# A change to a kernel

A Trainium2 kernel in raw Bass. Each change is traced through the code before it is run; then its result is given, and at the end why.

## The inputs

From the reference program:

~~~python
kernel_name = 'mk_seq_preln_d1_jaxref_r4_a7e169'
~~~

The reference program's inputs, by name, type and shape:

~~~text
L0_attn_x: float32 [4, 512, 512]
L0_attn_w_qkv: float32 [512, 1536]
L0_attn_w_out: float32 [512, 512]
L0_attn_ln_scale: float32 [32]
L0_attn_ln_bias: float32 [32]
L0_ffn_gate_weight: float32 [16, 512]
L0_ffn_expert_bias: float32 [16]
L0_ffn_gate_proj: float32 [16, 256, 512]
L0_ffn_up_proj: float32 [16, 256, 512]
L0_ffn_down_proj: float32 [16, 512, 256]
L0_ffn_shared_gate: float32 [256, 512]
L0_ffn_shared_up: float32 [256, 512]
L0_ffn_shared_down: float32 [512, 256]
~~~

## The kernel

This version passes the check below. Parts that the changes do not touch are left out, as marked.

~~~python
from contextlib import ExitStack
import numpy as np
import concourse.bass as bass
from concourse import mybir
F32 = mybir.dt.float32
F16 = mybir.dt.float16
I32 = mybir.dt.int32
ALU = mybir.AluOpType
ACT = mybir.ActivationFunctionType
AX_X = mybir.AxisListType.X
P = 128
B, N, E = 4, 512, 512
H, D = 16, 32
HG = P // D
NG = H // HG
T = B * N
MB = N // P
EC = E // P
NX, TOPK, NGR, GTOP = 16, 4, 4, 2
GSZ = NX // NGR
FF = 256
FC = FF // P
ROUTE_SCALE = 2.5
EPS = 1e-5
TB = T // P
RT = T * TOPK // P + NX
NT = TB + RT
WC = 32
XW = E + WC
XS, WS = 1024.0, 256.0
QS = 64.0
HMAX = 4096.0
NC6 = EC + FC
HC = NC6 // 2
PIECE = HC * E // 2
JB = T // P
NCOL = NX * JB
CH = NCOL // P
NEG = 1.0e30
class Tile:
    def __init__(self, r, lo):
        self.r, self.lo, self.par = r, lo, lo % 2
    def at(self, d=0):
        return self.lo + d if self.r is None else self.r * 2 + (self.lo + d)
    def plus(self, d):
        return Tile(self.r, self.lo + d)
    def uses(self, d=0):
        return self.lo // 2 + 1 + d if self.r is None else self.r + (self.lo // 2 + 1 + d)
    def is_(self, n):
        return self.r is None and self.lo == n
    def below(self, n):
        return self.r is None and self.lo < n
    def shared(self):
        return self.lo < TB
def tile_pairs(eng, lo, hi, step):
    with eng.Fori(0, (hi - lo) // 2) as r:
        step(Tile(r, lo))
        step(Tile(r, lo + 1))
def constants():
# ... lines 60 to 72 left out
    c["tie16"] = np.tile((e[None, :] < e[:, None]).reshape(1, NX * NX), (P, 1))
    g = np.arange(NGR)
    c["tie4"] = np.tile((g[None, :] < g[:, None]).reshape(1, NGR * NGR), (P, 1))
    c["iota"] = np.tile(np.arange(NCOL)[None, :], (P, 1))
# ... lines 77 to 83 left out
def build(nc, x, w_qkv, w_out, ln_scale, ln_bias, gate_w, expert_bias, w_experts, cst, out):
    ctx = ExitStack()
    with ctx:
        sb = lambda n, s, d=F32: ctx.enter_context(nc.sbuf_tensor(n, s, d))
        sem = lambda n: ctx.enter_context(nc.semaphore(n))
        x1_dram = nc.dram_tensor("x1_scratch", [TB, P, E], F32, kind="Internal").ap()
        xn_dram = nc.dram_tensor("xn_scratch", [T + P, XW], I32, kind="Internal").ap()
        w16_dram = nc.dram_tensor("w16_scratch", [(NX + 1) * P, 2, NC6, E], F16, kind="Internal").ap()
        EW = EC * 2 * FF
        arena = sb("arena", [P, (NX + 1) * EW])
        EARLY = 5
        SPLIT = 3
        stage = arena[:, EARLY * EW:EARLY * EW + 2 * HC * E].rearrange("p (j n) -> p j n", j=2)
        halves = arena[:, EARLY * EW + 2 * HC * E:EARLY * EW + 4 * HC * E].bitcast(F16).rearrange(
            "p (j h n) -> p j h n", j=2, h=2)
        top = [(EARLY + SPLIT) * EW]
        def over(shape):
            n = int(np.prod(shape))
            a = arena[:, top[0]:top[0] + n]
            top[0] += n
            assert top[0] <= (NX + 1) * EW
            return a.rearrange("p (a b) -> p a b", a=shape[0]) if len(shape) == 2 else a
        gu = arena[:].bitcast(F16).rearrange("p (e h c n) -> p e h c n", e=NX + 1, h=2, c=EC)
        low = lambda at, n: arena[:, at * EW:at * EW + n]
        split16 = lambda a: a.bitcast(F16).rearrange("p g (h n) -> p h g n", h=2)
        wqkv = low(0, EC * 3 * E).rearrange("p (a b) -> p a b", a=EC)
        attT = [low(3, NG * N).rearrange("p (a b) -> p a b", a=NG), over([NG, N])]
        q16 = [split16(a) for a in attT]
        k16 = [split16(low(4, NG * N).rearrange("p (a b) -> p a b", a=NG)), split16(over([NG, N]))]
        wout = over([EC, E])
        xnT = over([EC, N])
# ... lines 115 to 120 left out
        C = {k: sb("c_" + k, [P, v.shape[1]]) for k, v in cst.items()}
# ... lines 122 to 139 left out
        sa = lambda n, s, d=F32: att.enter_context(nc.sbuf_tensor(n, s, d))
# ... lines 141 to 168 left out
        sm = lambda n, s, d=F32: moe.enter_context(nc.sbuf_tensor(n, s, d))
# ... lines 170 to 183 left out
        bank = [ctx.enter_context(nc.psum_tensor(f"bank{i}", [P, 512], F32)) for i in range(8)]
        quad = lambda bk: bk[:].rearrange("p (c n) -> p c n", c=4)
        oct16 = lambda bk: bk[:].bitcast(F16).rearrange("p (c n) -> p c n", c=8)
        consts_in, wqkv_in, wout_in, experts_in = map(sem, ("consts_in", "wqkv_in", "wout_in", "experts_in"))
        stage_in = [sem("stage_in0"), sem("stage_in1")]
        halves_out = [sem("halves_out0"), sem("halves_out1")]
        hi_done, lo_done, xhi_done, xn16_ready, up_used = map(sem, (
            "hi_done", "lo_done", "xhi_done", "xn16_ready", "up_used"))
        xin_in, xres_in, x1_out, xn2_out = map(sem, ("xin_in", "xres_in", "x1_out", "xn2_out"))
        memset_done = sem("memset_done")
        var1, std1, xn_ready = sem("var1"), sem("std1"), sem("xn_ready")
        xT_ps, xT_sb, q_ps, k_ps, v_ps = map(sem, ("xT_ps", "xT_sb", "q_ps", "k_ps", "v_ps"))
        q_roped, k_roped, centred, squares, hvar, hstd, qkn_ready = map(sem, (
            "q_roped", "k_roped", "centred", "squares", "hvar", "hstd", "qkn_ready"))
        v_sb, qkT_ps, qkT_sb = sem("v_sb"), sem("qkT_ps"), sem("qkT_sb")
        qk_lo, high_written, norm_known, logits_sb = map(sem, ("qk_lo", "high_written", "norm_known", "logits_sb"))
        p4_done = [sem("p4_done_even"), sem("p4_done_odd")]
        scores_ps, sq_done, p4_masked, pv_done, att_done = map(sem, (
            "scores_ps", "sq_done", "p4_masked", "pv_done", "att_done"))
        proj_ps, x1_ready, var2, std2, xn2_ready = map(sem, ("proj_ps", "x1_ready", "var2", "std2", "xn2_ready"))
        x2T_ps, x2T_sb, logits_ps, scores_sig, sel_ready, pos_ps, ab_ready, tab_ps = map(sem, (
            "x2T_ps", "x2T_sb", "logits_ps", "scores_sig", "sel_ready", "pos_ps", "ab_ready", "tab_ps"))
        xn2_lo, places_here, table_added = map(sem, ("xn2_lo", "places_here", "table_added"))
        count_ps, tiles_known, ids_ps, ids_ready = map(sem, (
            "count_ps", "tiles_known", "ids_ps", "ids_ready"))
        weights_ready, weights_out, zeros_out, weights_here = map(sem, (
            "weights_ready", "weights_out", "zeros_out", "weights_here"))
        numbers = sem("numbers")
        xg_in = [sem("xg_in0"), sem("xg_in1")]
        rows_in = [sem("rows_in0"), sem("rows_in1")]
        wd_in = [sem("wd_in0"), sem("wd_in1")]
        added = sem("added")
        gT_ps, gT_sb, gu_ps, silu_done, h_ready, hT_ps, hT_sb, y_ps, y_sb = map(sem, (
            "gT_ps", "gT_sb", "gu_ps", "silu_done", "h_ready", "hT_ps", "hT_sb", "y_ps", "y_sb"))
        x1r_in = [sem("x1r_in0"), sem("x1r_in1")]
        fin_out = [sem("fin_out0"), sem("fin_out1")]
        ident_in = sem("ident_in")
        NCST = len(cst) - 1 + 6
        upto = lambda b, m: b * MB + m + 1
        v_turn = lambda b, m: b * MB + ((3, 1, 2, 4)[m] if b else m + 1)
        bkA, bkB = bank[4], bank[5]
        block = ctx.enter_context(nc.Block())
        FIRST = 11
        def all_tiles(eng, step, routing):
            for t in range(FIRST):
                step(Tile(None, t))
                routing(t)
            tile_pairs(eng, FIRST, TB - 1, step)
            for t in range(TB - 1, TB + 3):
                step(Tile(None, t))
            tile_pairs(eng, TB + 3, NT - 1, step)
            step(Tile(None, NT - 1))
        @block.sync
        def _(sp):
            sp.dma_start(xin[:], x[0]).then_inc(xin_in, 16)
            sp.dma_start(C["ident"][:], cst["ident"]).then_inc(ident_in, 16)
            sp.dma_start(wqkv, w_qkv).then_inc(wqkv_in, 16)
            for k, v in cst.items():
                if k != "ident":
                    sp.dma_start(C[k][:], v).then_inc(consts_in, 16)
            for j in range(HG):
                if j < 2:
                    sp.dma_start(ln_s[64 * j:64 * j + 64, :], ln_scale[64 * j:64 * j + 64, :]).then_inc(consts_in, 16)
                else:
                    sp.dma_start(ln_b[64 * j - 128:64 * j - 64, :], ln_bias[64 * j - 128:64 * j - 64, :]).then_inc(consts_in, 16)
            sp.dma_start(gwT[:], gate_w).then_inc(consts_in, 16)
            sp.dma_start(ebias[:], expert_bias).then_inc(consts_in, 16)
            sp.dma_start(xres[:], x[0]).then_inc(xres_in, 16)
            sp.dma_start(wout, w_out).then_inc(wout_in, 16)
            sp.wait_ge(memset_done, 1)
            zeros = s_p4[:, 0, 0:2, :].rearrange("p j n -> p (j n)")
            sp.dma_start(xn_dram[T:T + P, :], zeros[:, 0:XW].bitcast(I32)).then_inc(weights_out, 16)
            sp.dma_start(out[T:T + P, :], zeros[:, 0:E]).then_inc(zeros_out, 16)
            def load_half(n):
                if n >= 2:
                    sp.wait_ge(lo_done, 2 * (n - 1))
                e, j = divmod(n, 2)
                sp.dma_start(stage[:, j], w_experts[e][:, j]).then_inc(stage_in[j], 16)
            def store_half(n):
                sp.wait_ge(lo_done, 2 * (n + 1))
                e, j = divmod(n, 2)
                sp.dma_start(w16_dram[e * P:e * P + P, :, HC * j:HC * j + HC, :].rearrange("p h c n -> p h (c n)"),
                             halves[:, j]).then_inc(halves_out[j], 16)
            def load_expert(e):
                sp.dma_start(gu[:, bass.ds(e, 1)].rearrange("p a h c n -> p (a h) (c n)"),
                             w16_dram[bass.ds(e * P, P), :, 0:EC, :].rearrange("p h c n -> p h (c n)")
                             ).then_inc(experts_in, 16)
            def store_weights(b):
                sp.wait_ge(weights_ready, b + 1)
                sp.dma_start(xn_dram[N * b:N * b + N, E:XW].rearrange("(m p) e -> p m e", p=P),
                             wrow[:].bitcast(I32)).then_inc(weights_out, 16)
            def load_rows(t):
                k = t.par
                if not t.below(2):
                    sp.wait_ge(gT_ps, t.at(-1))
                sp.dma_start(xg[:, k, 0:E], xn_dram[bass.ds(t.at() * P, P), 0:E]).then_inc(rows_in[k], 16)
            NH = 2 * (NX + 1)
            load_half(0)
            load_half(1)
            def halves_of(b, lo, hi):
                for n in range(2 * MB * b + lo, 2 * MB * b + hi):
                    store_half(n)
                    load_half(n + 2)
# ... lines 287 to 320 left out
            def load_residual(t):
                sp.dma_start(x1r[:, t.par], x1_dram[bass.ds(t.at(), 1)].rearrange("m p e -> p (m e)")
                             ).then_inc(x1r_in[t.par], 16)
            def store_result(t):
                sp.wait_ge(y_sb, t.at(1))
                sp.dma_start(out[bass.ds(t.at() * P, P), :], yy[:, t.par]).then_inc(fin_out[t.par], 16)
            def load_down(t):
                k = t.par
                if not t.below(2):
                    sp.wait_ge(y_ps, t.at(-1))
                e = 0 if t.shared() else sp.value_load(expert_id[0:1, bass.ds(t.at(-TB), 1)], min_val=0, max_val=NX)
                sp.dma_start(wd[:, k].rearrange("p h c n -> p h (c n)"),
                             w16_dram[bass.ds(e * P, P), :, EC:NC6, :].rearrange("p h c n -> p h (c n)")
                             ).then_inc(wd_in[k], 16)
            def shared_step(t):
                if t.r is not None or t.lo < TB - 2:
                    load_rows(t.plus(2))
                if not t.below(3):
                    store_result(t.plus(-3))
                    load_residual(t.plus(-1))
            def shared_and_expert(t):
                shared_step(t)
                load_expert(t.at(EARLY + SPLIT - 1))
# ... lines 344 to 351 left out
            APART = NX - EARLY - SPLIT
# ... lines 353 to 373 left out
        def _(pe):
            pe.wait_ge(ident_in, 16)
            def transposed_rows(b, src, ready, m, done, bk):
                pe.wait_ge(ready, upto(b, m))
                for c in range(EC):
                    mm = pe.transpose(quad(bk)[:, c], src[:, m, c * P:c * P + P], ident)
                mm.then_inc(done, 1)
            def first_T(b, m, bk):
                transposed_rows(b, xin, xn_ready, m, xT_ps, bk)
            def second_T(b, m, bk):
                transposed_rows(b, xn2[b], xn2_ready, m, x2T_ps, bk)
            def qkv(b, m, w, bk, done):
                pe.wait_ge(xT_sb, upto(b, m))
                for c in range(EC):
                    mm = pe.matmul(bk[:], xnT[:, c, m * P:m * P + P], wqkv[:, c, w * E:w * E + E],
                                   start=(c == 0), stop=(c == EC - 1))
                mm.then_inc(done, 1)
            def qk_transposes(b, m, bq, bk):
                pe.wait_ge(qkn_ready, upto(b, m))
                for w, to in enumerate((bq, bk)):
                    for g in range(NG):
                        mm = pe.transpose(quad(to)[:, g], qkn[:, w * E + g * P:w * E + g * P + P], ident)
                    mm.then_inc(qkT_ps, 1)
            def logits(b, m, bk):
                pe.wait_ge(x2T_sb, upto(b, m))
                for c in range(EC):
                    mm = pe.matmul(bk[:, m * NX:m * NX + NX], x2T[b][:, m, c, :], gwT[:, c, :],
                                   start=(c == 0), stop=(c == EC - 1))
                if m == MB - 1:
                    mm.then_inc(logits_ps, 1)
            def places(b, bk):
                pe.wait_ge(sel_ready, b + 1)
                for m in range(MB):
                    o = bk[:, m * NX:m * NX + NX]
                    pe.matmul(o, C["before"][:], sel[:, m, :], start=True, stop=False)
                    mm = pe.matmul(o, ones[:], seen[:, m, :], start=False, stop=True)
                mm.then_inc(pos_ps, 1)
            def table(b, bk):
                pe.wait_ge(ab_ready, b + 1)
                for h in range(CH):
                    for i in range(MB * TOPK):
                        mm = pe.matmul(bk[:, h * P:h * P + P], rb[:, i, h * P:h * P + P], ra[:, i, :],
                                       start=(i == 0), stop=(i == MB * TOPK - 1))
                mm.then_inc(tab_ps, 1)
# ... lines 418 to 431 left out
            def values(b, i):
                g, kb = divmod(i, MB)
                if kb == 0 and b + g:
                    pe.wait_ge(att_done, b * NG + g)
                for n in range(2):
                    for j in range(HG):
                        if n == 0:
                            pe.wait_ge(p4_masked, b * (NG * MB * HG) + (HG * i + j + 1))
                        r = slice(D * j, D * j + D)
                        w = vtok[b % 2][:, kb, (g * HG + j) * D:(g * HG + j) * D + D] if n == 0 else ones[:, 0:D]
# ... lines 442 to 444 left out
            def projection(b):
                pe.wait_ge(wout_in, 16)
                pe.wait_ge(sq_done, (b + 1) * (NG * MB * HG))
                for g in range(NG):
                    pe.wait_ge(att_done, b * NG + (g + 1))
                    for m in range(MB):
                        mm = pe.matmul(bank[m][:], attT[b % 2][:, g, m * P:m * P + P], wout[:, g, :],
                                       start=(g == 0), stop=(g == NG - 1))
                        if g == NG - 1:
                            mm.then_inc(proj_ps, 1)
# ... lines 455 to 607 left out
            def gather_T(t):
                k = t.par
                if t.shared():
                    pe.wait_ge(rows_in[k], t.uses() * 16)
                else:
                    pe.wait_ge(xg_in[k], t.plus(-TB).uses() * 16)
                if not t.below(2):
                    pe.wait_ge(gT_sb, t.at(-1))
                for c in range(2 * EC):
                    mm = pe.transpose(oct16(bank[k])[:, c], xg[:, k, 0:E].bitcast(F16)[:, c * P:c * P + P], ident16[:])
                mm.then_inc(gT_ps, 1)
            def gate_up(t, e, chunks):
                k = t.par
                for c in chunks:
                    for xh, wh in ((0, 0), (0, 1), (1, 0)):
                        w = gu[:, 0, wh, c, :] if e is None else gu[:, bass.ds(e, 1), wh, c, :]
                        mm = pe.matmul(bank[2 + k][:], xgT[:, k, xh * EC + c, :], w,
                                       start=(c == 0 and xh + wh == 0), stop=(c == EC - 1 and xh == 1))
                return mm
            def hidden_T(t):
                k = t.par
                pe.wait_ge(h_ready, t.at(1))
                if not t.below(1):
                    pe.wait_ge(hT_sb, t.at())
                for c in range(2 * FC):
                    mm = pe.transpose(oct16(bank[4])[:, c], h16[:, k, c // FC, (c % FC) * P:(c % FC) * P + P], ident16[:])
                mm.then_inc(hT_ps, 1)
            def down(t):
                k = t.par
                pe.wait_ge(hT_sb, t.at(1))
                pe.wait_ge(wd_in[k], 16 if t.shared() else t.plus(-TB).uses(1) * 16)
                if not t.below(2):
                    pe.wait_ge(y_sb, t.at(-1))
                for c in range(FC):
                    for hh_, wh in ((0, 0), (0, 1), (1, 0)):
                        mm = pe.matmul(bank[5 + k][:], hT[:, k, hh_ * FC + c, :], wd[:, k, wh, c, :],
                                       start=(c == 0 and hh_ + wh == 0), stop=(c == FC - 1 and hh_ == 1))
                mm.then_inc(y_ps, 1)
            def step(t):
# ... lines 647 to 650 left out
                pe.wait_ge(gT_sb, t.at(1))
                if not t.below(2):
                    pe.wait_ge(h_ready, t.at(-1))
                gate_up(t, e, range(EC - 1))
                if not t.is_(0):
                    hidden_T(t.plus(-1))
                gate_up(t, e, range(EC - 1, EC)).then_inc(gu_ps, 1)
                if not t.is_(NT - 1):
                    gather_T(t.plus(1))
                if not t.is_(0):
                    down(t.plus(-1))
            def routing(t):
# ... lines 663 to 667 left out
                    pe.wait_ge(sel_ready, B + 1)
                    pe.matmul(bank[7][:, 0:NX], ones[:], seen[:, 0, :], start=True, stop=True).then_inc(count_ps, 1)
                elif t == 10:
                    pe.wait_ge(tiles_known, 1)
                    for h in range(CH):
                        pe.matmul(bank[7][:, 0:RT], slot_tab[:, h, :], tile_hot[:, h, :], start=(h == 0), stop=(h == CH - 1))
                    for h in range(CH):
                        mm = pe.matmul(bank[7][:, RT:2 * RT], C["col_id"][:, h * P:h * P + P], tile_hot[:, h, :],
                                       start=(h == 0), stop=(h == CH - 1))
                    mm.then_inc(ids_ps, 1)
            pe.wait_ge(experts_in, 16 * EARLY)
            gather_T(Tile(None, 0))
            all_tiles(pe, step, routing)
            hidden_T(Tile(None, NT - 1))
            down(Tile(None, NT - 1))
        @block.scalar
        def _(act):
            act.wait_ge(memset_done, 1)
            def split_hi(j, q, n):
                a = slice(q * PIECE, q * PIECE + PIECE)
                act.activation(halves[:, j, 0, a], stage[:, j, a], ACT.Copy, scale=WS).then_inc(high_written, 1)
                act.wait_ge(high_written, n)
                act.activation(stage[:, j, a], stage[:, j, a], ACT.Copy, scale=WS).then_inc(hi_done, 1)
            def split_next(b, i):
                j, q = i // 2 % 2, i % 2
                if q == 0:
                    act.wait_ge(stage_in[j], b * (16 * MB) + 16 * (i // 4 + 1))
                    if i >= 4 or b:
                        act.wait_ge(halves_out[j], b * (16 * MB) + 16 * (i // 4))
                split_hi(j, q, b * (NG * MB) + (i + 1))
            def copy_rows(b, m, bk):
                act.wait_ge(x2T_ps, upto(b, m))
                if b < B - 1:
                    act.wait_ge(xn2_lo, upto(b, m))
                act.activation(x2T[b][:, m], quad(bk), ACT.Copy).then_inc(x2T_sb, 1)
            def copy_logits(b, bk):
                act.wait_ge(logits_ps, b + 1)
                act.activation(logit[:], bk[:, 0:MB * NX], ACT.Copy).then_inc(logits_sb, 1)
            def gate_scores(b):
                act.wait_ge(logits_sb, b + 1)
                act.activation(sc[:].rearrange("p m e -> p (m e)"), logit[:], ACT.Sigmoid).then_inc(scores_sig, 1)
            def qkT(b, m, bq, bk, ws=(0, 1)):
                for w in ws:
                    dst, ps = ((q16[b % 2], bq), (k16[b % 2], bk))[w]
                    act.wait_ge(qkT_ps, 2 * upto(b, m) - 1 + w)
                    act.activation(dst[:, 0, :, m * P:m * P + P], quad(ps), ACT.Identity,
                                   bias=ln_b[:, 0:1], scale=ln_s[:, 0:1])
                    if b + m:
                        act.wait_ge(qk_lo, 2 * upto(b, m) - 3 + w)
                    act.activation(qk32[:, w, :].rearrange("p (c n) -> p c n", c=4), quad(ps), ACT.Identity,
                                   bias=ln_b[:, 0:1], scale=ln_s[:, 0:1]).then_inc(qkT_sb, 1)
            def deviation(n):
                act.wait_ge(var1, n)
                act.activation(first[:, 0, :], mv[:, :, 1], ACT.Sqrt, bias=eps[:, 0:1]).then_inc(std1, 1)
            def first_norm(n, ms):
                act.wait_ge(norm_known, n)
                for m in ms:
                    act.activation(xin[:, m, :], xin[:, m, :], ACT.Identity, bias=first[:, 2, m:m + 1],
                                   scale=first[:, 1, m:m + 1]).then_inc(xn_ready, 1)
            def copy_first(b, m, bk):
                act.wait_ge(xT_ps, upto(b, m))
                act.activation(xnT[:, :, m * P:m * P + P], quad(bk), ACT.Copy).then_inc(xT_sb, 1)
            def copy_v(b, m, bk):
                act.wait_ge(v_ps, v_turn(b, m))
                if m == 1 and b >= 2:
                    act.wait_ge(xn2_out, 16 * (b - 1))
                act.activation(vtok[b % 2][:, m, :], bk[:], ACT.Copy).then_inc(v_sb, 1)
            def head_squares(b, m):
                act.wait_ge(centred, upto(b, m))
                act.activation(t2, t1, ACT.Square).then_inc(squares, 1)
            def head_deviation(b, m):
                act.wait_ge(hvar, upto(b, m))
                act.activation(hs[:, 1, :], hs[:, 0, :], ACT.Sqrt, bias=eps[:, 0:1], scale=1.0 / D).then_inc(hstd, 1)
            def row_deviation(b):
                act.wait_ge(var2, b + 1)
                act.activation(sd[:], mv[:, :, 1], ACT.Sqrt, bias=eps[:, 0:1]).then_inc(std2, 1)
            def rows_hi(b):
                for m in range(MB):
                    act.wait_ge(xn2_ready, upto(b, m))
                    act.activation(xn16[b % 2][:, m, 0, :], xn2[b][:, m, :], ACT.Copy, scale=XS).then_inc(xhi_done, 1)
            def fourth(b, i, j):
                act.wait_ge(sq_done, b * (NG * MB * HG) + (HG * i + j + 1))
                if i >= 2:
                    act.wait_ge(pv_done, b * (NG * MB) + (i - 1))
                w = N - P * (i % MB)
                act.activation(s_p4[:, i % 2, j, 0:w], s_sq[:, j, 0:w], ACT.Square).then_inc(p4_done[1], 1)
            def square(b, i, j):
                act.wait_ge(scores_ps, b * (NG * MB * HG) + (HG * i + j + 1))
                if i:
                    act.wait_ge(p4_done[j % 2], b * (NG * MB * 2) + (2 * i - 1 + j // 2))
                w = N - P * (i % MB)
                act.activation(s_sq[:, j, 0:w], bank[j][:, 0:w], ACT.Square, scale=1.0 / (QS * QS)).then_inc(sq_done, 1)
            def ahead(b, i):
                nb, pb, lb, m, p = b + 1, b - 1, b + 2, i // MB, i % MB
                if p == 0 and m:
                    qkT(nb, m - 1, bkA, bkB, (0,))
                elif p == 1:
                    if m:
                        copy_v(nb, m, bkA)
                    elif b:
                        copy_first(nb, 3, bkA)
                    if i == 5 and b:
                        copy_rows(pb, 1, bkB)
                    elif i == 9 and b:
                        copy_logits(pb, bkB)
                        gate_scores(pb)
                    elif i == 13 and lb < B:
                        copy_first(lb, 1, bkB)
                elif i == 10:
                    copy_v(nb, 0, bkB)
                elif i == 3 and b:
                    copy_rows(pb, 0, bkA)
                elif i == 6 and b:
                    copy_rows(pb, 2, bkB)
                elif i == 7 and b:
                    copy_rows(pb, 3, bkA)
                elif i == 11 and lb < B:
                    copy_first(lb, 0, bkA)
                elif i == 14 and lb < B:
                    copy_first(lb, 2, bkB)
            def last_ahead(b, i):
                pb = b - 1
                if i == 3:
                    copy_rows(pb, 0, bkA)
                    copy_rows(pb, 1, bkB)
                elif i == 4:
                    copy_rows(pb, 2, bkA)
                    copy_rows(pb, 3, bkB)
                elif i == 6:
                    copy_logits(pb, bkA)
                    gate_scores(pb)
            def sequence(b):
                nb, lb = b + 1, b + 2
                for i in range(NG * MB):
                    m, p = divmod(i, MB)
                    if nb < B:
# ... lines 804 to 858 left out
            def copy_hidden(t):
                k = t.par
                act.wait_ge(hT_ps, t.at(1))
                if not t.below(2):
                    act.wait_ge(y_ps, t.at(-1))
                act.activation(hT[:, k], oct16(bank[4])[:, 0:2 * FC], ACT.Copy).then_inc(hT_sb, 1)
            def copy_T(t):
                k = t.par
                act.wait_ge(gT_ps, t.at(1))
                if not t.below(2):
                    act.wait_ge(gu_ps, t.at(-1))
                act.activation(xgT[:, k], oct16(bank[k]), ACT.Copy).then_inc(gT_sb, 1)
            def step(t):
                k = t.par
                if not t.is_(0):
                    copy_hidden(t.plus(-1))
                act.wait_ge(gu_ps, t.at(1))
                if not t.below(2):
                    act.wait_ge(up_used, t.at(-1))
                act.activation(sg[:, k], bank[2 + k][:, 0:FF], ACT.Silu, scale=1.0 / (XS * WS)).then_inc(silu_done, 1)
                if not t.is_(NT - 1):
                    copy_T(t.plus(1))
            act.wait_ge(xn16_ready, B)
            copy_T(Tile(None, 0))
            all_tiles(act, step, lambda t: split_next(B, t) if t < 4 else None)
            copy_hidden(Tile(None, NT - 1))
        @block.gpsimd
        def _(pool):
            pool.memset(eps[:], EPS)
            pool.memset(ones[:], 1.0)
            pool.memset(seen[:, 0, :], 0.0)
            pool.memset(slot_tab[:], 0.0)
            pool.memset(wrow[:], 0.0)
            pool.memset(s_p4[:, 0, 0:2, :], 0.0)
            pool.drain()
            pool.memset(tile_hot[:], 0.0).then_inc(memset_done, 1)
            pool.wait_ge(consts_in, 16 * NCST)
            def sequence(b):
                for i in range(NG * MB):
                    for j in range(HG):
                        pool.wait_ge(p4_done[j % 2], b * (NG * MB * 2) + (2 * i + j // 2 + 1))
                        d = s_p4[:, i % 2, j, 0:P]
                        pool.tensor_tensor(d, d, C["causal"][:], ALU.mult).then_inc(p4_masked, 1)
                    split_lo(b, i)
            def split_lo(b, i):
                j, q = i // 2 % 2, i % 2
                a = slice(q * PIECE, q * PIECE + PIECE)
                pool.wait_ge(hi_done, b * (NG * MB) + (i + 1))
                pool.tensor_tensor(halves[:, j, 1, a], stage[:, j, a], halves[:, j, 0, a], ALU.subtract
                                   ).then_inc(lo_done, 1)
            for b in range(B):
                sequence(b)
            for i in range(4):
                split_lo(B, i)
            def weight(t):
                k = t.par
                pool.wait_ge(gT_ps, t.at(1))
                pool.wait_ge(h_ready, t.at(-1))
                e = pool.value_load(expert_id[0:1, bass.ds(t.at(-TB), 1)], min_val=0, max_val=NX)
                pool.tensor_copy(wr[:, k:k + 1], xg[:, k, E:XW].bitcast(F32)[:, bass.ds(e, 1)]
                                 ).then_inc(weights_here, 1)
            def gather_numbers(t, again=False):
                if not t.below(TB + 2):
                    pool.wait_ge(xg_in[t.par], t.plus(-TB).uses(0 if again else -1) * 16)
                pool.tensor_copy(gidx[:, t.par:t.par + 1], row_id[:, bass.ds(t.at(-TB), 1)]).then_inc(numbers, 1)
            def scatter_numbers(t):
                pool.tensor_copy(sidx[:, t.par:t.par + 1], row_id[:, bass.ds(t.at(-TB), 1)]).then_inc(numbers, 1)
            def gather(t):
                k = t.par
                pool.indirect_dma_start(out=xg[:, k], out_offset=None, in_=xn_dram,
                                        in_offset=bass.IndirectOffsetOnAxis(ap=gidx[:, k:k + 1], axis=0)
                                        ).then_inc(xg_in[k], 16)
            def scatter(t):
                k = t.par
                pool.indirect_dma_start(out=out, out_offset=bass.IndirectOffsetOnAxis(ap=sidx[:, k:k + 1], axis=0),
                                        in_=yy[:, k], in_offset=None, compute_op=ALU.add).then_inc(added, 16)
            def weight_and_rows(t):
                weight(t.plus(-2))
                pool.wait_ge(weights_here, t.at(-1 - TB))
                pool.wait_ge(numbers, t.at(-1 - TB) * 2 if not t.below(TB + 4) else t.at(2 - TB))
                if t.is_(NT - 1):
                    gather_numbers(t.plus(-1), again=True)
                else:
                    gather_numbers(t.plus(1))
                gather(t)
            def step(t):
                weight_and_rows(t)
                pool.wait_ge(y_sb, t.at(-3))
                pool.wait_ge(added, t.at(-4 - TB) * 16)
                scatter_numbers(t.plus(-3))
                scatter(t.plus(-4))
# ... lines 950 to 990 left out
        def _(dve):
            heads = lambda a: a.rearrange("p (h d) -> p h d", d=D)
            per_head = lambda a: a.unsqueeze(2).to_broadcast([P, 2 * H, D])
            def norm_stats(m, src, last):
                dve.bn_stats(st[:, m, :], src[:, m, :])
                if last is not None:
                    dve.drain()
                    for k in range(MB):
                        i = dve.bn_aggr(mv[:, k, :], st[:, k, :])
                    i.then_inc(last, 1)
            def normed(dst, src, ready):
                dve.reciprocal(sd[:], sd[:])
                dve.drain()
                for m in range(MB):
                    dve.tensor_scalar(dst[:, m, :], src[:, m, :], mv[:, m, 0:1], sd[:, m:m + 1],
                                      ALU.subtract, ALU.mult).then_inc(ready, 1)
            fl = lambda a: a.rearrange("p m e -> p (m e)")
            n1, n2 = MB * NGR, MB * NGR * 2
# ... lines 1009 to 1012 left out
            def compare(val, n):
                q = "p (m e f) -> p m e f"
                c1 = cmp1[:, 0:MB * n * n].rearrange(q, m=MB, e=n)
                c2 = cmp2[:, 0:MB * n * n].rearrange(q, m=MB, e=n)
                f = val.unsqueeze(2).to_broadcast([P, MB, n, n])
                e = val.unsqueeze(3).to_broadcast([P, MB, n, n])
                dve.tensor_tensor(c1, f, e, ALU.is_gt)
                dve.tensor_tensor(c2, f, e, ALU.is_equal)
                dve.drain()
            def ranks(dst, n, tie):
                q = "p (m e f) -> p m e f"
                c1 = cmp1[:, 0:MB * n * n].rearrange(q, m=MB, e=n)
                c2 = cmp2[:, 0:MB * n * n].rearrange(q, m=MB, e=n)
                dve.tensor_tensor(c2, c2, tie.rearrange("p (e f) -> p e f", e=n).unsqueeze(1).to_broadcast(
                    [P, MB, n, n]), ALU.mult)
                dve.drain()
                dve.tensor_tensor(c1, c1, c2, ALU.add)
                dve.drain()
                dve.tensor_reduce(dst, c1, AX_X, ALU.add)
                dve.drain()
# ... lines 1033 to 1051 left out
            def group_choice():
                gs = gp[:, 6, 0:n1].rearrange("p (m g) -> p m g", m=MB)
                compare(gs, NGR)
                ranks(gp[:, 7, 0:n1].rearrange("p (m g) -> p m g", m=MB), NGR, C["tie4"][:])
                dve.tensor_scalar(gp[:, 5, 0:n1], gp[:, 7, 0:n1], float(GTOP), None, ALU.is_lt)
                dve.drain()
                dve.tensor_scalar(gp[:, 4, 0:n1], gp[:, 5, 0:n1], NEG, -NEG, ALU.mult, ALU.add)
                dve.tensor_tensor(groups(mb[:]), groups(bi[:]), member(gp[:, 5, 0:n1]), ALU.mult)
                dve.drain()
                dve.tensor_tensor(groups(mb[:]), groups(mb[:]), member(gp[:, 4, 0:n1]), ALU.add)
                dve.drain()
            def expert_choice():
                ranks(rank[:], NX, C["tie16"][:])
                dve.tensor_scalar(sel[:], rank[:], float(TOPK), None, ALU.is_lt)
                dve.drain()
                for m in range(MB):
                    i = dve.tensor_tensor(seen[:, m + 1, :], seen[:, m, :], sel[:, m, :], ALU.add)
                    if m == MB - 1:
                        i.then_inc(sel_ready, 1)
                    dve.drain()
# ... lines 1072 to 1088 left out
            def chosen(dst, val, read=None):
                c1 = cmp1[:, 0:MB * TOPK * NX].rearrange("p (m k e) -> p m k e", m=MB, k=TOPK)
                i = dve.tensor_tensor(c1, oh, val, ALU.mult)
                if read is not None:
                    i.then_inc(read, 1)
                dve.drain()
                dve.tensor_reduce(dst, c1, AX_X, ALU.add)
                dve.drain()
            def choice_values():
                chosen(ek[:], C["iota"][:, 0:NX].unsqueeze(1).unsqueeze(1).to_broadcast([P, MB, TOPK, NX]))
# ... lines 1099 to 1114 left out
            def place_rows(m):
                for i in range(m * TOPK, m * TOPK + TOPK):
                    dve.tensor_scalar(ra[:, i, :], C["iota"][:, 0:P], kf[:, 0, i:i + 1], None, ALU.is_equal)
                    k = dve.tensor_scalar(rb[:, i, :], C["iota"][:], kf[:, 1, i:i + 1], tok4[:, i // TOPK:i // TOPK + 1],
                                          ALU.is_equal, ALU.mult)
                if m == MB - 1:
                    k.then_inc(ab_ready, 1)
            def add_table(b, bk):
                dve.wait_ge(tab_ps, b + 1)
                dve.tensor_tensor(slot_tab[:].rearrange("p h r -> p (h r)"), slot_tab[:].rearrange("p h r -> p (h r)"),
                                  bk[:, 0:NCOL], ALU.add).then_inc(table_added, 1)
            def first_norm_stats(n):
                dve.wait_ge(xin_in, n * 16)
                for m in range(MB):
                    norm_stats(m, xin, var1 if m == MB - 1 else None)
            def first_norm(n):
                dve.wait_ge(std1, n)
                dve.reciprocal(first[:, 1, :], first[:, 0, :])
                dve.drain()
                dve.scalar_tensor_tensor(out=first[:, 2, :], in0=mv[:, :, 0], scalar=-1.0, in1=first[:, 1, :],
                                         op0=ALU.mult, op1=ALU.mult).then_inc(norm_known, 1)
            def finish(b, g):
                blocks = lambda a: a.rearrange("p (c i) -> p c i", i=D)
                a = attT[b % 2][:, g, :]
                dve.wait_ge(pv_done, b * (NG * MB) + (g * MB + MB))
                dve.transpose(a, bank[7][:])
                dve.drain()
                dve.reciprocal(inv[:], blocks(a)[:, :, 0])
                dve.drain()
                dve.transpose(blocks(a), inv[:].unsqueeze(2).to_broadcast([P, N // D, D]))
                dve.drain()
                dve.tensor_tensor(a, bank[6][:], a, ALU.mult).then_inc(att_done, 1)
            def split_qk(b, m):
                for w, dst in enumerate((q16[b % 2], k16[b % 2])):
                    dve.wait_ge(qkT_sb, 2 * upto(b, m) - 1 + w)
                    dve.tensor_tensor(dst[:, 1, :, m * P:m * P + P], qk32[:, w, :].rearrange("p (c n) -> p c n", c=4),
                                      dst[:, 0, :, m * P:m * P + P], ALU.subtract).then_inc(qk_lo, 1)
            def rope(b, m, w, src, ready, done):
                dve.wait_ge(ready, upto(b, m))
                cos = C["rope_cos"][:, m * D:m * D + D].unsqueeze(1).to_broadcast([P, H, D])
                ps, a1, a2 = heads(src[:]), heads(t1[:, w * E:w * E + E]), heads(t2[:, w * E:w * E + E])
                dve.tensor_tensor(a1, ps, cos, ALU.mult)
                for h in range(2):
                    lo, hi = h * D // 2, (1 - h) * D // 2
                    sin = C["rope_sin"][:, m * D + lo:m * D + lo + D // 2].unsqueeze(1).to_broadcast([P, H, D // 2])
                    i = dve.tensor_tensor(a2[:, :, lo:lo + D // 2], ps[:, :, hi:hi + D // 2], sin, ALU.mult)
                i.then_inc(done, 1)
            def rope_q(b, m, src):
                dve.drain()
                rope(b, m, 0, src, q_ps, q_roped)
            def rope_k(b, m, src):
                rope(b, m, 1, src, k_ps, k_roped)
            def centre(b, m):
                dve.drain()
                dve.tensor_tensor(t1, t1, t2, ALU.add)
                dve.drain()
                dve.tensor_reduce(hs[:, 0, :], heads(t1), AX_X, ALU.add)
                dve.drain()
                dve.tensor_scalar(hs[:, 0, :], hs[:, 0, :], 1.0 / D, None, ALU.mult)
                dve.drain()
                dve.tensor_tensor(heads(t1), heads(t1), per_head(hs[:, 0, :]), ALU.subtract).then_inc(centred, 1)
            def head_variance(b, m):
                dve.wait_ge(squares, upto(b, m))
                dve.tensor_reduce(hs[:, 0, :], heads(t2), AX_X, ALU.add).then_inc(hvar, 1)
            def head_normed(b, m):
                dve.wait_ge(hstd, upto(b, m))
                dve.reciprocal(hs[:, 2, :], hs[:, 1, :])
                dve.drain()
                if b + m:
                    dve.wait_ge(qkT_ps, 2 * (b * MB + m))
                dve.tensor_tensor(heads(qkn[:]), heads(t1), per_head(hs[:, 2, :]), ALU.mult).then_inc(qkn_ready, 1)
            def fourths(b, i):
                kb = i % MB
                if i >= 2:
                    dve.wait_ge(pv_done, b * (NG * MB) + (i - 1))
                for j in (0, 2):
                    dve.wait_ge(sq_done, b * (NG * MB * HG) + (HG * i + j + 1))
                    s2 = s_sq[:, j, 0:N - P * kb]
                    dve.tensor_tensor(s_p4[:, i % 2, j, 0:N - P * kb], s2, s2, ALU.mult).then_inc(p4_done[0], 1)
            def rows_lo(b):
                for m in range(MB):
                    dve.wait_ge(xhi_done, upto(b, m))
                    i = dve.scalar_tensor_tensor(out=xn16[b % 2][:, m, 1, :], in0=xn2[b][:, m, :], scalar=XS,
                                                 in1=xn16[b % 2][:, m, 0, :], op0=ALU.mult, op1=ALU.subtract)
                    i.then_inc(xn2_lo, 1)
                dve.drain()
                dve.engine_nop().then_inc(xn16_ready, 1)
            def row_stats():
                for m in range(MB):
                    norm_stats(m, xres, var2 if m == MB - 1 else None)
            def row_normed(b):
                if b < B - 1:
                    dve.wait_ge(x1_out, 16 * (b + 1))
                dve.wait_ge(std2, b + 1)
                normed(xn2[b], xres, xn2_ready)
            def add_residual(b):
                dve.wait_ge(xres_in, b * 16 + 16)
                for m in range(MB):
                    dve.wait_ge(proj_ps, upto(b, m))
                    dve.tensor_tensor(xres[:, m, :], xres[:, m, :], bank[m][:], ALU.add).then_inc(x1_ready, 1)
                dve.drain()
            def ahead(b, i):
                nb, lb, m, p = b + 1, b + 2, i // MB, i % MB
                if p == 1 and m:
                    finish(b, m - 1)
                elif p == 2 and (m < MB - 1 or lb < B):
                    rope_q(nb if m < MB - 1 else lb, (m + 1) % MB, bkA)
                elif p == 3 and (m < MB - 1 or lb < B):
                    rope_k(nb if m < MB - 1 else lb, (m + 1) % MB, bkB)
            def behind(b, i):
                nb, pb, lb, m, p = b + 1, b - 1, b + 2, i // MB, i % MB
                if p == 0:
                    if m:
                        split_qk(nb, m - 1)
                    head_variance(nb, m)
                elif p == 1:
                    head_normed(nb, m)
                elif p == 3 and (m < MB - 1 or lb < B):
                    centre(nb if m < MB - 1 else lb, (m + 1) % MB)
                if i == 4 and lb < B:
                    first_norm_stats(lb + 1)
                if i == 6 and lb < B:
                    first_norm(lb + 1)
                if b == 0:
                    return
                if i == 0:
                    row_stats()
                elif i == 1:
                    row_normed(pb)
                elif i == 2:
                    if b >= 2:
                        add_table(b - 2, bkB)
                    rows_lo(pb)
                elif i == 9:
                    group_sums(pb)
                elif i == 10:
                    group_choice()
                    compare(mb[:], NX)
                elif i == 12:
                    expert_choice()
                elif i == 14:
                    choice_weights(pb)
                    choice_values()
                elif i == 15:
                    choice_places(pb, bkA)
            def last_behind(b, i):
                pb = b - 1
                if i == 0:
                    row_stats()
                elif i == 1:
                    add_table(pb - 1, bkB)
                    row_normed(pb)
                elif i == 2:
                    rows_lo(pb)
                elif i == 6:
                    group_sums(pb)
                elif i == 7:
                    group_choice()
                elif i == 8:
                    compare(mb[:], NX)
                elif i == 9:
                    expert_choice()
                elif i == 10:
                    choice_weights(pb)
                elif i == 11:
                    choice_values()
                    choice_places(pb, bkB)
                elif 12 <= i < 12 + MB:
                    place_rows(i - 12)
            def sequence(b):
                nb, lb = b + 1, b + 2
                for i in range(NG * MB):
                    if nb < B:
                        ahead(b, i)
                        fourths(b, i)
                        behind(b, i)
                    else:
                        if i % MB == 1 and i > 1:
                            finish(b, i // MB - 1)
                        fourths(b, i)
                        last_behind(b, i)
                if nb < B:
                    finish(b, NG - 1)
                    split_qk(nb, 3)
                    if b:
                        for m in range(MB):
                            place_rows(m)
                else:
                    finish(b, NG - 1)
                    add_table(b - 1, bkA)
                add_residual(b)
            first_norm_stats(1)
            first_norm(1)
            dve.wait_ge(consts_in, 16 * NCST)
            dve.wait_ge(memset_done, 1)
            dve.tensor_copy(ident16[:], C["ident16"][:])
            dve.tensor_scalar(ln_s[:], ln_s[:], QS, None, ALU.mult)
            dve.tensor_scalar(ln_b[:], ln_b[:], QS, None, ALU.mult)
            dve.wait_ge(weights_out, 16)
            dve.wait_ge(zeros_out, 16)
# ... lines 1315 to 1371 left out
            def find_rows():
                dve.wait_ge(ids_ps, 1)
                dve.tensor_scalar(free[:], bank[7][:, 0:RT], 0.0, C["free_row"][:, 0:1], ALU.is_equal, ALU.mult)
                dve.drain()
                dve.scalar_tensor_tensor(out=free[:], in0=bank[7][:, 0:RT], scalar=-1.0, in1=free[:],
                                         op0=ALU.add, op1=ALU.add)
                dve.tensor_copy(expert_id[:], bank[7][:, RT:2 * RT])
                dve.drain()
                dve.tensor_copy(row_id[:], free[:]).then_inc(ids_ready, 1)
# ... lines 1381 to 1401 left out
            def hidden(t):
# ... lines 1403 to 1423 left out
                dve.scalar_tensor_tensor(out=h16[:, k, 1], in0=h, scalar=hsc[:, k, 2:3], in1=h16[:, k, 0],
                                         op0=ALU.mult, op1=ALU.subtract).then_inc(h_ready, 1)
            def output(t):
                k = t.par
# ... lines 1428 to 1441 left out
            def step(t):
                hidden(t)
                if not t.is_(0):
                    output(t.plus(-1))
            all_tiles(dve, step, routing)
            output(Tile(None, NT - 1))
def kernel(**inputs):
# ... lines 1449 to 1458 left out
    arrays = {
# ... lines 1460 to 1462 left out
        "ln_scale": put(np.tile(a["attn_ln_scale"], HG)[:, None]),
        "ln_bias": put(np.tile(a["attn_ln_bias"], HG)[:, None]),
        "gate_w": put(a["ffn_gate_weight"].T.reshape(EC, P, NX).transpose(1, 0, 2)),
        "expert_bias": put(np.tile(a["ffn_expert_bias"][None, :], (P, 1))),
# ... lines 1467 to 1470 left out
    dram = lambda n, v: nc.dram_tensor(n, v.shape, F32, kind="ExternalInput").ap()
    aps = {k: dram(k, v) for k, v in arrays.items()}
    cst = {k: dram("const_" + k, v) for k, v in consts.items()}
    out = nc.dram_tensor("out", (T + P, E), F32, kind="ExternalOutput").ap()
# ... lines 1475 to 1479 left out
~~~

## The check

Each version is built for the chip and then run in the instruction-level simulator with its race detector on. The run must end, and the outputs must be finite and agree with the reference within bounds. A version can fail by a data race, a semaphore race, a deadlock, NaN or inf, wrong values, a read of memory that it has not written, or a refusal by the build. The simulator fills memory that was never written with NaN and refuses most reads of bytes that still belong to an earlier tile.

## Change 1, to the kernel above

~~~diff
--- before.py
+++ after.py
@@ -683,8 +683,11 @@
         @block.scalar
         def _(act):
             act.wait_ge(memset_done, 1)
-            def split_hi(j, q, n):
+            def split_hi(j, q, n, once):
                 a = slice(q * PIECE, q * PIECE + PIECE)
+                if once:
+                    act.activation(halves[:, j, 0, a], stage[:, j, a], ACT.Copy, scale=WS).then_inc(hi_done, 1)
+                    return
                 act.activation(halves[:, j, 0, a], stage[:, j, a], ACT.Copy, scale=WS).then_inc(high_written, 1)
                 act.wait_ge(high_written, n)
                 act.activation(stage[:, j, a], stage[:, j, a], ACT.Copy, scale=WS).then_inc(hi_done, 1)
@@ -694,7 +697,7 @@
                     act.wait_ge(stage_in[j], b * (16 * MB) + 16 * (i // 4 + 1))
                     if i >= 4 or b:
                         act.wait_ge(halves_out[j], b * (16 * MB) + 16 * (i // 4))
-                split_hi(j, q, b * (NG * MB) + (i + 1))
+                split_hi(j, q, max(b - 1, 0) * (NG * MB) + (i + 1) if b < B else (B - 2) * (NG * MB) + (i + 1), b in (0, B - 1))
             def copy_rows(b, m, bk):
                 act.wait_ge(x2T_ps, upto(b, m))
                 if b < B - 1:
@@ -899,7 +902,8 @@
                         pool.wait_ge(p4_done[j % 2], b * (NG * MB * 2) + (2 * i + j // 2 + 1))
                         d = s_p4[:, i % 2, j, 0:P]
                         pool.tensor_tensor(d, d, C["causal"][:], ALU.mult).then_inc(p4_masked, 1)
-                    split_lo(b, i)
+                    if b not in (0, B - 1):
+                        split_lo(b, i)
             def split_lo(b, i):
                 j, q = i // 2 % 2, i % 2
                 a = slice(q * PIECE, q * PIECE + PIECE)
@@ -1199,6 +1203,12 @@
                     i.then_inc(xn2_lo, 1)
                 dve.drain()
                 dve.engine_nop().then_inc(xn16_ready, 1)
+            def split_lo(b, i):
+                j, q = i // 2 % 2, i % 2
+                a = slice(q * PIECE, q * PIECE + PIECE)
+                dve.wait_ge(hi_done, b * (NG * MB) + (i + 1))
+                dve.scalar_tensor_tensor(out=halves[:, j, 1, a], in0=stage[:, j, a], scalar=WS, in1=halves[:, j, 0, a],
+                                         op0=ALU.mult, op1=ALU.subtract).then_inc(lo_done, 1)
             def row_stats():
                 for m in range(MB):
                     norm_stats(m, xres, var2 if m == MB - 1 else None)
@@ -1287,12 +1297,18 @@
                     if nb < B:
                         ahead(b, i)
                         fourths(b, i)
+                        if i and b == 0:
+                            split_lo(b, i - 1)
                         behind(b, i)
                     else:
                         if i % MB == 1 and i > 1:
                             finish(b, i // MB - 1)
                         fourths(b, i)
+                        if i:
+                            split_lo(b, i - 1)
                         last_behind(b, i)
+                if b in (0, B - 1):
+                    split_lo(b, NG * MB - 1)
                 if nb < B:
                     finish(b, NG - 1)
                     split_qk(nb, 3)
~~~

### Trace

1. The hunks.
 - `split_hi` gains `once`. When it is true, one activation writes `halves[:, j, 0, a]` and increments `hi_done`; `high_written` and the in-place scaling of `stage` are skipped.
 - `split_next` passes a new `high_written` count, and `once` is true for b = 0 and b = 3.
 - The gpsimd `sequence` calls `split_lo` only for b = 1 and 2. The four tail calls `split_lo(B, i)` remain.
 - The vector block gains its own `split_lo`. It waits on `hi_done`, reads `stage` and the high half, writes `halves[:, j, 1, a]` and increments `lo_done`.
 - The vector `sequence` calls it for b = 0 and b = 3, at i-1 after `fourths(b, i)`, and for index 15 after the loop.

2. Arithmetic. The old low half was (stage·WS) − hi, with stage scaled by ScalarE. The new one is `scalar=WS`, `op0=ALU.mult, op1=ALU.subtract`, so stage·WS − hi from an unscaled stage. For b = 1, 2 and the tail, `once` is false, so stage is still scaled before the pool subtracts. WS = 256 is a power of two, so the values agree.

3. `high_written` counts. It now rises only in b = 1, b = 2 and the tail. For b = 1, i = 0 the wait is max(0,0)·16 + 1 = 1, and the first increment makes it 1. For b = 2, i = 0 it is 17, after 16 increments from b = 1. For the tail it is (4−2)·16 + 1 = 33, after 32. Each wait matches its own increment.

4. `hi_done` counts. One increment per piece remains in every phase, all from ScalarE. DVE waits for b·16 + i + 1: 1 to 16 for b = 0 and 49 to 64 for b = 3. Pool waits for 17 to 48 and 65 to 68. These agree, and they protect the read of the high half.

5. Operands. `stage` is F32 and `halves` F16, both SBUF views of `arena` starting at partition 0. Two SBUF inputs in one quadrant do not meet the hang condition that the Trainium skill gives for VectorE. PIECE = 3·512/2 = 768 elements for all three operands, so the shapes match. The DVE neighbours, `fourths` before and `behind` after, use `s_sq`, `s_p4`, `hs`, `t1` and the like, and none reads `halves`.

6. Does the new position deadlock? ScalarE at (0,4) waits `halves_out[0]` ≥ 16, so `store_half(0)` must see `lo_done` ≥ 2. That is DVE `split_lo(0,1)`, called at i = 2. A middle trip, (0,8), needs half n = 2, hence `lo_done` ≥ 6, which `split_lo(0,5)` at i = 6 supplies. The last, (0,15), comes after the loop. The chain has slack on the printed lines; ScalarE's own `sequence` and the sync calls to `halves_of` are left out.

7. `lo_done` now has two incrementing engines: DVE gives 1–16, pool 17–48, DVE 49–64, pool 65–68. The sync waits `sp.wait_ge(lo_done, 2 * (n + 1))` and `2 * (n - 1)` are totals, so each change of engine needs the earlier engine's last increment ordered before the later engine's first.

8. First handover, DVE `split_lo(0,15)` to pool `split_lo(1,0)`. Pool first masks (1,0), waiting `p4_done[0]` ≥ 33, which DVE `fourths(1,0)` raises. Between them DVE runs `finish(0, 3)`, which contains `dve.drain()`. So DVE increment 16 lands before `p4_done[0]` reaches 33, and pool increment 17 follows. That handover is ordered.

9. Third handover, DVE `split_lo(3,15)` to pool `split_lo(4,0)`. Pool needs `hi_done` ≥ 65, which comes from `split_next(B, 0)` in ScalarE's `all_tiles`. Before it stands `act.wait_ge(xn16_ready, B)`, and the fourth `xn16_ready` comes from DVE `rows_lo` after `dve.drain()`. The printed `sequence` runs `split_lo(3,15)` and `add_residual(3)` and leaves `rows_lo(3)` for afterwards, since it needs `xn2[3]`. Ordered as well.

10. Second handover, pool `split_lo(2,15)` (increment 48) to DVE `split_lo(3,0)` (increment 49). DVE waits `hi_done` ≥ 49, from ScalarE `split_next(3,0)`, which has j = 0. It waits `stage_in[0]` ≥ 208 and `halves_out[0]` ≥ 192.
 - `halves_out[0]` = 192 means n = 22 stored, which needs `lo_done` ≥ 46.
 - `stage_in[0]` = 208 means `load_half(24)` was issued, which needs `lo_done` ≥ 2·23 = 46.
 - Half 23 is j = 1 and its last piece is pool (2,15). Neither wait covers it.

11. Is there another path from pool (2,15) to DVE (3,0)? After its masks for (2,15), pool signals only through `lo_done` and, later, the `p4_masked` of (3,0).
 - `finish(2,3)` waits on `pv_done`, which depends on `p4_masked` of (2,15). Those increments precede `split_lo(2,15)` in pool program order, so they say nothing of it.
 - `add_residual(2)` waits `xres_in` and `proj_ps`, with the same limit.
 - `fourths(3,0)` and `fourths(3,1)` wait only on `sq_done`; the `pv_done` wait needs i ≥ 2.
 - ScalarE `square(3,1,j)` waits `scores_ps`, incremented by TensorE, and `p4_done`, incremented by DVE and ScalarE; neither is incremented by pool.
 - `row_normed(2)` waits `x1_out`, but in `last_behind(3,1)`, after `split_lo(3,0)`.

12. The remaining path is through TensorE: `values(3,0)` waits for `p4_masked` of (3,0). If it came before scores (3,1), DVE would be ordered. The order of `scores` and `values` in TensorE's `sequence` is left out. `s_p4[:, i % 2]` is double-buffered, and the writers of (b,i) wait for `pv_done` ≥ b·16 + i − 1, that is for values(i−2) only. This fits scores running ahead of the previous values, in which case no path exists.

13. Consequence. With `lo_done` at 47, either pool (2,15) or DVE (3,0) can make it 48. `store_half(23)` waits 48 and would read `halves[:, 1]` while pool may still be writing its last 768 low elements. `load_half(25)` also waits 48 and would overwrite `stage[:, 1]`, which pool still reads. The wait can thus be met by either of two unordered increments.

14. Weighing. Arithmetic, counts, operands and two of the three handovers hold. The handover at b = 2 to b = 3 has no printed order, and its first symptom would be the semaphore wait itself, with the data race on half 23 behind it. On normal timing values would come out right, since pool usually finishes early. The forecast is a semaphore race on `lo_done`, with doubt left by the unseen TensorE order.

Verdict before the run: it fails with a semaphore race (chance of passing: 30 in 100).

### Result

The version failed with a semaphore race.

~~~text
SemaphoreRace: DVE (I-8624) increments semaphore 109:lo_done from 48 to 49 and is not ordered after SP (I-196)'s wait for it >= 48, which can be met by Pool (I-6886) (incremented it to 48) and also by this update: on hardware the wait may pass after either.
~~~

## Trying a fix

Steps 10 to 13 found this: Pool (I-6886) lifts `lo_done` to 48, DVE (I-8624) from 48 to 49, and SP (I-196) waits for 48. DVE must count Pool's 48 before piece (3,0); inside the vector `split_lo` the wait is nearest the unordered increment.

~~~diff
--- before.py
+++ after.py
@@ -1207,4 +1207,6 @@
                 j, q = i // 2 % 2, i % 2
                 a = slice(q * PIECE, q * PIECE + PIECE)
+                if b == B - 1 and i == 0:
+                    dve.wait_ge(lo_done, b * (NG * MB))
                 dve.wait_ge(hi_done, b * (NG * MB) + (i + 1))
                 dve.scalar_tensor_tensor(out=halves[:, j, 1, a], in0=stage[:, j, a], scalar=WS, in1=halves[:, j, 0, a],
~~~

DVE's 49 now follows all 48 increments that SP's wait counts, so it can no longer stand in for one. The new wait needs only Pool (2,15), whose `hi_done` 48 precedes the 49 that DVE already needs, so no cycle arises. The handovers at 16 and 64 rest on steps 8 and 9. A later fault hidden by this stop is the remaining doubt. Chance of passing: 88 in 100.

The patched version passed the check.

The run confirms that with the added wait the check finds no race and no deadlock; the patched version was not run on a chip. The patch cures the fault: DVE's first low half of b = 3 follows Pool's last of b = 2. It gives up their possible overlap. The handovers into b = 1 and into the tail got no wait of their own and still rest on the order in steps 8 and 9, the latter partly inferred.

## Why change 1 failed

For a wait for at least a count, an increment that the wait did not count is safe when it is ordered after the wait, or after the increments that the wait counted. Before the change, Pool alone raised `lo_done`, in its program order, and that protected SP's totals.

A chip could be harmed. The Trainium skill's architecture overview says engines run in parallel and synchronize only through semaphores. With Pool one piece behind and DVE supplying the missing increment, half 23 could be stored with Pool's last 768 low elements unwritten, and `stage[:, 1]` reloaded while Pool reads it. Not run.

The trace in hindsight. Steps 10 and 11 decided it and hold: both ScalarE waits behind DVE's piece rest on a smaller total than the one SP waits for, which leaves the b = 2 to b = 3 handover open.

Step 12 rested on TensorE's left-out order of `scores` and `values`; the result settles that it gave no protecting order. What step 11 says of `xres_in` rested on SP's left-out order in the same way, and the result bears it out. Step 9 placed `rows_lo(3)` after the printed `sequence` by inference, and step 6 leaned on unseen ScalarE and SP calls. The remark in step 14 that Pool usually finishes early is a guess, not run. The data race on half 23 that step 14 puts behind the semaphore race is closed in the patched version too: DVE's increments of b = 3 come after Pool's last of b = 2, so none of them can stand in for it.

To carry over. When part of a loop's work moves to a second engine but keeps incrementing the same counting semaphore, check at each change of engine that the new engine's first increment is ordered behind the old engine's last or behind the waits for it, by tracing the counts the new engine actually waits for.
